# A change to a kernel

A Trainium2 kernel in raw Bass. Each change is traced through the code before it is run; then its result is given, and at the end why.

## The inputs

From the reference program:

~~~python
kernel_name = 'mk_decoder_preln_d1_seqx_r4_97a3f2'
~~~

The reference program's inputs, by name, type and shape:

~~~text
x: float32 [32, 112, 256]
ctx_1024: float32 [32, 375, 256]
L0_attn_wq: float32 [256, 8, 128]
L0_attn_wk: float32 [256, 8, 128]
L0_attn_wv: float32 [256, 8, 128]
L0_attn_wo: float32 [8, 128, 256]
L0_ffn_w1: float32 [1024, 256]
L0_ffn_b1: float32 [1024]
L0_ffn_w2: float32 [256, 1024]
L0_ffn_b2: float32 [256]
~~~

## The kernel

This version passes the check below. Parts that the changes do not touch are left out, as marked.

~~~python
from contextlib import ExitStack
from typing import Any, NamedTuple
import numpy as np
import concourse.bass as bass
from concourse import mybir
F32 = mybir.dt.float32
F16 = mybir.dt.float16
F32R = mybir.dt.float32r
BF16 = mybir.dt.bfloat16
I16 = mybir.dt.int16
ACT = mybir.ActivationFunctionType
ALU = mybir.AluOpType
AX_X = mybir.AxisListType.X
P = 128
BANK = 512
SLOTS = 4
UNROLL = 4
LN_EPS, RMS_EPS = 1e-5, 1e-6
QK_SCALE = 1.0 / 128.0
QK_LIFT = 32.0
GELU_C0 = float(np.sqrt(2.0 / np.pi))
GELU_C1 = GELU_C0 * 0.044715
ACT_FRAC, W_FRAC = 16.0, 64.0
Q_MIN, Q_MAX = -128.0, 127.0
ROTARY_BASE = 2500
# ... lines 26 to 28 left out
    def plus(self, d):
        return Batch(self.base, self.off + d)
    def inside(self, total):
        return not isinstance(self.base, int) or 0 <= self.base + self.off < total
    def has(self, d):
        return not isinstance(self.base, int) or self.base + self.off - d >= 0
FIRST, SECOND, THIRD = Batch(0, -1), Batch(0, 0), Batch(0, 1)
def done(j):
    return j.base + j.off + 1
def half(j, n):
    return (j.base + j.off) * 2 + n + 1
def landed(j):
    return j.base * (16 // SLOTS) + 16 * (j.off // SLOTS) + 16
def decoder_layer(nc, x, ctx_rows, wq, wk, wv, wo, w1, b1, w2, b2, tables, out):
    B, T, M = x.shape
    S = ctx_rows.shape[1]
    _, H, D = wq.shape
    HD = H * D
    F = w1.shape[0]
    MC = M // P
    FC = F // P
    SC = 3
    SP = S // SC
    HH = H // 2
    HALF = D // 2
    VW = D + 1
    OH = BANK // VW
    assert S == SC * SP and D == P and HH * T <= BANK and SP <= P and B % UNROLL == 0 and UNROLL % SLOTS == 0
    with ExitStack() as stack:
        def sb(name, shape, dt=F32):
            return stack.enter_context(nc.sbuf_tensor(name, shape, dt))
        def sem(name):
            return stack.enter_context(nc.semaphore(name))
        ident = sb("ident", [P, P])
        ident_b = sb("ident_b", [P, P], BF16)
        cos_t = sb("cos_t", [T, D])
        sin_t = sb("sin_t", [T, D])
# ... lines 66 to 78 left out
        on = place[0:T, 5 * HD:6 * HD]
# ... lines 80 to 98 left out
        rstd = [sb(f"rstd{n}", [T, 1]) for n in range(3)]
        wait_cell = sb("wait_cell", [1, 3])
        pool_cell = sb("pool_cell", [1, 1])
        xn1 = sb("xn1", [T, M])
        xnT_hi = sb("xnT_hi", [P, MC, T], F32R)
        xnT_lo = sb("xnT_lo", [P, MC, T], F32R)
        qk = sb("qk", [T, 2, HD])
        sq = sb("sq", [T, 2, HD])
        turn_c = sb("turn_c", [T, 2, HD])
        turn_s = sb("turn_s", [T, 2, HD])
        ss = sb("ss", [T, 2, H])
        ms = sb("ms", [T, 2, H])
        rms = sb("rms", [T, 2, H])
        qkn = sb("qkn", [T, 2, HD])
        qkT_hi = sb("qkT_hi", [P, 2, H * T], F16)
        qkT_lo = sb("qkT_lo", [P, 2, H * T], F16)
        v_sb = sb("v_sb", [T, H, VW])
        rden = sb("rden", [T, H])
        oT_hi = sb("oT_hi", [P, H, T], F32R)
        oT_lo = sb("oT_lo", [P, H, T], F32R)
# ... lines 119 to 138 left out
        psum = stack.enter_context(nc.psum_tensor("psum", [P, 8, BANK], F32))
        def bank(n, width, dt=F32):
            return psum[:, n, 0:width] if dt == F32 else psum[:, n, :].bitcast(dt)[:, 0:width]
        qT_ps, kT_ps = psum[:, 0:2, 0:HH * T], psum[:, 2:4, 0:HH * T]
        q_ps, k_ps, v_ps = psum[0:T, 4:6, :], psum[0:T, 2:4, :], psum[0:T, 0:2, :]
        s_ps = psum[0:T, 0:2, 0:HH * T]
        o_ps = psum[0:T, 4:7, 0:OH * VW]
# ... lines 146 to 168 left out
        xnT_hi_done, q_copied, q_squared, k_copied, k_squared, v_copied, qT_hi_done, kT_hi_done = map(sem, (
            "xnT_hi_done", "q_copied", "q_squared", "k_copied", "k_squared", "v_copied", "qT_hi_done", "kT_hi_done"))
# ... lines 171 to 177 left out
        xn1_done, xnT_lo_done, q_summed, k_summed, q_cos_done, k_cos_done, q_sin_done, k_sin_done, q_turned, k_turned = map(sem, (
            "xn1_done", "xnT_lo_done", "q_summed", "k_summed", "q_cos_done", "k_cos_done", "q_sin_done", "k_sin_done", "q_turned", "k_turned"))
        q_ms_done, k_ms_done, q_rms_done, k_rms_done, q_normed, k_normed, rden_done, on_done = map(sem, (
            "q_ms_done", "k_ms_done", "q_rms_done", "k_rms_done", "q_normed", "k_normed", "rden_done", "on_done"))
# ... lines 182 to 187 left out
        N_TABLES = 3
        qk_summed, qk_turned = (q_summed, k_summed), (q_turned, k_turned)
        cos_done, sin_done = (q_cos_done, k_cos_done), (q_sin_done, k_sin_done)
        qk_ms_done, qk_rms_done, qk_normed = (q_ms_done, k_ms_done), (q_rms_done, k_rms_done), (q_normed, k_normed)
        qk_copied, qk_squared = (q_copied, k_copied), (q_squared, k_squared)
# ... lines 193 to 206 left out
        def _(sp):
            def load_x(j):
                sp.dma_start(x_in[:, j.off % SLOTS, :], x_at(j)).then_inc(x_landed[j.off % SLOTS], 16)
            def load_ctx(j):
                sp.dma_start(ctx_in[:, j.off % 2], ctx_at(j)).then_inc(ctx_landed[j.off % SLOTS], 16)
            def x_at(j):
                return x[bass.ds(j.base + j.off, 1)].rearrange("o t m -> (o t) m")
            def ctx_at(j):
                return ctx_rows[bass.ds(j.base + j.off, 1)].rearrange("o (p c) m -> (o p) c m", c=SC)
            load_x(Batch(0, 0))
            for src, dst in ((tables[0:P, 0:P], ident[:, :]), (tables[P:P + T, 0:D], cos_t[:, :]),
                             (tables[P + T:P + 2 * T, 0:D], sin_t[:, :])):
                sp.dma_start(dst, src).then_inc(table_in, 16)
            for n, w in enumerate((wq, wk, wv)):
                for c in range(MC):
# ... lines 222 to 224 left out
            sp.dma_start(b1_raw[:, :], b1.rearrange("(p c) -> p c", c=FC)).then_inc(b_in, 16)
            sp.dma_start(b2_raw[:, :], b2.rearrange("(o f) -> o f", o=1).broadcast_to([T, M])).then_inc(b_in, 16)
            load_ctx(Batch(0, 0))
            sp.wait_ge(w_lo_done, 3 * MC)
# ... lines 229 to 255 left out
        def _(pool):
            pool.memset(nhalf[:, :], -0.5).then_inc(const_done, 1)
            pool.memset(ln_eps[:, :], LN_EPS).then_inc(const_done, 1)
            pool.memset(rms_eps[:, :], RMS_EPS / QK_LIFT ** 2).then_inc(const_done, 1)
            pool.memset(v_sb[:, :, D:VW], 1.0).then_inc(const_done, 1)
            pool.memset(pool_cell[:, :], 0.0).then_inc(const_done, 1)
            pool.wait_ge(const_done, 5)
            pool.wait_ge(table_in, 16 * N_TABLES)
            def carry_wait():
                pool.tensor_tensor(pool_cell[:, :], pool_cell[:, :], pool_cell[:, :], ALU.mult)
            def root(n, j):
                if n < 2:
                    pool.wait_ge(mv_done[n], done(j))
                    pool.tensor_tensor(ve[n][:, :], mv[n][:, 1:2], ln_eps[:, :], ALU.add).then_inc(ve_done[n], 1)
                pool.wait_ge(ve_done[n], done(j))
                pool.tensor_tensor(rstd[n][:, :], ve[n][:, :], nhalf[:, 0:1], ALU.pow).then_inc(rstd_done[n], 1)
            def rms_root(w, j):
                pool.wait_ge(qk_summed[w], done(j))
                pool.tensor_tensor(ms[:, w, :], ss[:, w, :], rms_eps[:, :], ALU.add).then_inc(qk_ms_done[w], 1)
                pool.wait_ge(qk_ms_done[w], done(j))
                pool.tensor_tensor(rms[:, w, :], ms[:, w, :], nhalf[:, 0:H], ALU.pow).then_inc(qk_rms_done[w], 1)
            def turn_sin(w, j):
                pool.wait_ge(qk_copied[w], done(j))
                halves = qk[:, w, :].rearrange("t (h two f) -> t h two f", two=2, f=HALF)[:, :, ::-1, :]
                table = sin_t[:, :].rearrange("t (two f) -> t two f", two=2).unsqueeze(1).broadcast_to([T, H, 2, HALF])
                pool.tensor_tensor(turn_s[:, w, :].rearrange("t (h two f) -> t h two f", two=2, f=HALF),
                                   halves, table, ALU.mult).then_inc(sin_done[w], 1)
            def turn_cos_k(j):
                pool.wait_ge(k_copied, done(j))
                pool.tensor_tensor(turn_c[:, 1, :].rearrange("t (h d) -> t h d", h=H),
                                   qk[:, 1, :].rearrange("t (h d) -> t h d", h=H),
                                   cos_t[:, :].unsqueeze(1).broadcast_to([T, H, D]), ALU.mult).then_inc(k_cos_done, 1)
            def split_g(j):
                pool.wait_ge(g_hi_done, done(j))
                pool.tensor_tensor(g_lo[:, :, :].rearrange("s c t -> s (c t)"), g[:, :],
                                   g_hi[:, :, :].rearrange("s c t -> s (c t)").bitcast(F32),
                                   ALU.subtract).then_inc(g_lo_done, 1)
            def split_ctx(j):
                pool.wait_ge(ctx_hi_done, done(j))
                pool.tensor_tensor(ctx_lo[:, :, :], ctx_in[:, j.off % 2], ctx_hi[:, :, :].bitcast(F32),
                                   ALU.subtract).then_inc(ctx_lo_done, 1)
            def add_b2(j):
                pool.wait_ge(x3_done, done(j))
                pool.tensor_tensor(x3b[:, :], x3[:, :], b2_rows[:, :], ALU.add).then_inc(x3b_done, 1)
            def mask_later_keys(j):
                pool.wait_ge(exp_done, done(j))
                carry_wait()
                p = p_sb.rearrange("k (h t) -> k h t", h=H)
                pool.affine_select(out=p, in_=p, compare_op=ALU.is_ge, fill=0.0, base=0,
                                   pattern=[[0, H], [1, T]], channel_multiplier=-1).then_inc(p_done, 1)
            def body(i):
                a, b, c, d, n, m = i, i.plus(-1), i.plus(-2), i.plus(-3), i.plus(1), i.plus(2)
                A, B_, C, D_, N, M_ = (j.inside(B) for j in (a, b, c, d, n, m))
                if i is FIRST:
                    root(0, n)
                if A:
                    turn_sin(0, a)
                if B_:
                    mask_later_keys(b)
                if A:
                    rms_root(0, a)
                if C:
                    split_g(c)
                if A:
                    turn_sin(1, a)
                    if i is not SECOND:
                        turn_cos_k(a)
                if C:
                    root(2, c)
                if A:
                    rms_root(1, a)
                if B_:
                    split_ctx(b)
                if C:
                    add_b2(c)
# ... lines 331 to 336 left out
        def _(dve):
            def fixed(out_, in_):
                return dve.tensor_scalar(out_, in_, Q_MAX, Q_MIN, ALU.min, ALU.max)
            dve.wait_ge(table_in, 16 * N_TABLES)
            dve.tensor_copy(ident_b[:, :], ident[:, :]).then_inc(ident_b_done, 1)
            def layer_stats(*norms):
                for n, rows, j in norms:
                    dve.bn_stats(stat[n][:, :], rows).then_inc(stat_done[n], 1)
                for n, rows, j in norms:
# ... lines 346 to 348 left out
                    if n == 2:
                        dve.wait_ge(mv_done[n], done(j))
                        dve.tensor_scalar(ve[n][:, :], mv[n][:, 1:2], LN_EPS, 1.0 / ACT_FRAC ** 2,
                                          ALU.add, ALU.mult).then_inc(ve_done[n], 1)
            def x_rows(j):
                return 0, x_in[:, j.off % SLOTS, :], j
            def x2_rows(j):
                return 1, x2[:, j.off % 2, :], j
            def wait_x(j):
                dve.wait_ge(x_landed[j.off % SLOTS], landed(j))
            def normalise_x(j):
                dve.wait_ge(rstd_done[0], done(j))
                dve.tensor_scalar(xn1[:, :], x_in[:, j.off % SLOTS, :], mv[0][:, 0:1], rstd[0][:, 0:1],
                                  ALU.subtract, ALU.mult).then_inc(xn1_done, 1)
            def split_xnT(j):
                dve.wait_ge(xnT_hi_done, done(j))
                dve.tensor_tensor(xnT_lo[:, :, :].rearrange("p c t -> p (c t)"), xnT_ps,
                                  xnT_hi[:, :, :].rearrange("p c t -> p (c t)").bitcast(F32),
                                  ALU.subtract).then_inc(xnT_lo_done, 1)
            def split_projection(n):
                for c in range(MC):
                    dve.wait_ge(w_hi_done, n * MC + c + 1)
                    dve.tensor_tensor(wqkv_lo[:, c, n, :], w_raw[:, c, n, :], wqkv_hi[:, c, n, :].bitcast(F32),
                                      ALU.subtract).then_inc(w_lo_done, 1)
            def clip_weights(n):
                dve.wait_ge(w_int_done, n + 1)
                fixed((w1_q, w2_q)[n], (w1_int[:, :, :], w2_int)[n]).then_inc(w_q_done, 1)
            def fixed_biases():
                dve.wait_ge(b_in, 32)
                dve.tensor_scalar(b1_int[:, :], b1_raw[:, :], W_FRAC, None, ALU.mult).then_inc(b_int_done, 1)
                dve.tensor_scalar(b2_int[:, :], b2_raw[:, :], W_FRAC, None, ALU.mult).then_inc(b_int_done, 1)
                dve.wait_ge(b_int_done, 2)
                fixed(b1_clip[:, :], b1_int[:, :]).then_inc(b_clip_done, 1)
                fixed(b2_clip[:, :], b2_int[:, :]).then_inc(b_clip_done, 1)
                dve.wait_ge(b_clip_done, 2)
                dve.tensor_scalar(b1_col[:, :], b1_clip[:, :], ACT_FRAC / W_FRAC, None, ALU.mult).then_inc(b_done, 1)
                dve.tensor_scalar(b2_rows[:, :], b2_clip[:, :], 1.0 / W_FRAC, None, ALU.mult).then_inc(b_done, 1)
            def split_wo():
                dve.wait_ge(wo_done, 1)
                dve.tensor_tensor(wo_lo[:, :, :], wo_raw, wo_hi[:, :, :].bitcast(F32), ALU.subtract).then_inc(wo_done, 1)
            def normalise_x2(j):
                dve.wait_ge(rstd_done[1], done(j))
                dve.tensor_scalar(xn2[:, :], x2[:, j.off % 2, :], mv[1][:, 0:1], rstd[1][:, 0:1],
                                  ALU.subtract, ALU.mult).then_inc(xn2_done, 1)
            def sum_squares(w, j, hs=slice(0, H)):
                dve.wait_ge(qk_squared[w], done(j))
                return dve.tensor_reduce(ss[:, w, hs], heads(sq[:, w, :])[:, hs, :], AX_X, ALU.add)
            def heads(ap):
                return ap.rearrange("t (h d) -> t h d", h=H)
            def turn_cos(w, j):
                dve.wait_ge(qk_copied[w], done(j))
                dve.tensor_tensor(heads(turn_c[:, w, :]), heads(qk[:, w, :]),
                                  cos_t[:, :].unsqueeze(1).broadcast_to([T, H, D]), ALU.mult).then_inc(cos_done[w], 1)
            def turn(w, j):
                dve.wait_ge(cos_done[w], done(j))
                dve.wait_ge(sin_done[w], done(j))
                dve.tensor_tensor(turn_c[:, w, :], turn_c[:, w, :], turn_s[:, w, :], ALU.add).then_inc(qk_turned[w], 1)
            def normalise_qk(w, j):
                dve.wait_ge(qk_turned[w], done(j))
                dve.wait_ge(qk_rms_done[w], done(j))
                dve.tensor_tensor(heads(qkn[:, w, :]), heads(turn_c[:, w, :]),
                                  rms[:, w, :].unsqueeze(2).broadcast_to([T, H, D]), ALU.mult).then_inc(qk_normed[w], 1)
            def gelu_inner(j):
                dve.wait_ge(h_squared, done(j))
                dve.scalar_tensor_tensor(out=h_t[:, :], in0=h_sq[:, :], scalar=GELU_C0, in1=h_ps,
                                         op0=ALU.add, op1=ALU.mult).then_inc(h_u_done, 1)
            def gelu_outer(j):
                dve.wait_ge(tanh_done, done(j))
                dve.scalar_tensor_tensor(out=g[:, :], in0=h_t[:, :], scalar=1.0,
                                         in1=h_ps, op0=ALU.add, op1=ALU.mult).then_inc(g_done, 1)
            def normalise_o(j):
                dve.wait_ge(o_ready, done(j))
                full = H // OH
                rest = H - full * OH
                parts = ((o_ps[:, 0:full, :], slice(0, full * OH), full, OH),
                         (o_ps[:, full:full + 1, 0:rest * VW], slice(full * OH, H), 1, rest))
                for ps, hs, nb, nh in parts:
                    v = ps.rearrange("t b (h e) -> t b h e", e=VW)
                    dve.reciprocal(rden[:, hs].rearrange("t (b h) -> t b h", b=nb).unsqueeze(3),
                                   v[:, :, :, D:VW]).then_inc(rden_done, 1)
                dve.wait_ge(rden_done, 2 * done(j))
                for ps, hs, nb, nh in parts:
                    v = ps.rearrange("t b (h e) -> t b h e", e=VW)
                    dst = on[:, hs.start * D:hs.stop * D].rearrange("t (b h d) -> t b h d", b=nb, h=nh)
                    r = rden[:, hs].rearrange("t (b h) -> t b h", b=nb).unsqueeze(3).broadcast_to([T, nb, nh, D])
                    last = dve.tensor_tensor(dst, v[:, :, :, 0:D], r, ALU.mult)
                last.then_inc(on_done, 1)
            def residual_ctx(j):
                dve.wait_ge(ctxout_ready, done(j))
                dve.scalar_tensor_tensor(out=x3[:, :], in0=ctx_ps, scalar=0.5, in1=x2[:, j.off % 2, :],
                                         op0=ALU.mult, op1=ALU.add).then_inc(x3_done, 1)
                dve.wait_ge(x3_done, done(j))
                layer_stats((2, x3[:, :], j))
            def quantise_x3(j):
                dve.wait_ge(rstd_done[2], done(j))
                dve.tensor_scalar(xq_int[:, :], x3[:, :], mv[2][:, 0:1], rstd[2][:, 0:1],
                                  ALU.subtract, ALU.mult).then_inc(xq_int_done, 1)
                dve.wait_ge(xq_int_done, done(j))
                fixed(xq[:, :], xq_int[:, :]).then_inc(xq_done, 1)
            def split_qkT(w, j):
                dve.wait_ge((qT_hi_done, kT_hi_done)[w], done(j))
                dve.tensor_tensor(qkT_lo[:, w, :].rearrange("p (b n) -> p b n", b=2), (qT_ps, kT_ps)[w],
                                  qkT_hi[:, w, :].rearrange("p (b n) -> p b n", b=2),
                                  ALU.subtract).then_inc((qT_lo_done, kT_lo_done)[w], 1)
            def split_oT(n, j):
                dve.wait_ge(oT_hi_done, half(j, n))
                hs = slice(n * HH, (n + 1) * HH)
                dve.tensor_tensor(oT_lo[:, hs, :].rearrange("p h t -> p (h t)"), oT_ps[:, n, :],
                                  oT_hi[:, hs, :].rearrange("p h t -> p (h t)").bitcast(F32),
                                  ALU.subtract).then_inc(oT_lo_done, 1)
            def clip_hidden(j):
                for n in range(2):
                    dve.wait_ge(f_int_done, half(j, n))
                    dve.tensor_scalar(f_q[:, n * FC // 2:(n + 1) * FC // 2, :].rearrange("p c t -> p (c t)"),
                                      f_int[:, n * FC // 2 * T:(n + 1) * FC // 2 * T], Q_MAX, None,
                                      ALU.min).then_inc(f_q_done, 1)
            def residual_attention(j):
                dve.wait_ge(y_ready, done(j))
                dve.tensor_tensor(x2[:, j.off % 2, :], y_ps, x_in[:, j.off % SLOTS, :], ALU.add).then_inc(x2_done, 1)
            def residual_out(j):
                dve.wait_ge(f2_ready, done(j))
                dve.wait_ge(x3b_done, done(j))
                if j.has(SLOTS):
                    dve.wait_ge(out_stored[j.off % SLOTS], landed(j.plus(-SLOTS)))
                dve.scalar_tensor_tensor(out=y_out[:, j.off % SLOTS, :], in0=f2_ps, scalar=1.0 / (ACT_FRAC * W_FRAC),
                                         in1=x3b[:, :], op0=ALU.mult, op1=ALU.add).then_inc(out_done, 1)
            def body(i):
                a, b, c, d, n, m = i, i.plus(-1), i.plus(-2), i.plus(-3), i.plus(1), i.plus(2)
                A, B_, C, D_, N, M_ = (j.inside(B) for j in (a, b, c, d, n, m))
# ... lines 478 to 485 left out
                if i is FIRST:
                    wait_x(n)
                    layer_stats(x_rows(n))
                if i is THIRD:
                    fixed_biases()
                if i is FIRST:
                    normalise_x(n)
                    split_xnT(n)
                    split_projection(0)
                    split_projection(1)
                    split_projection(2)
                if A:
                    turn_cos(0, a)
                if N and i is not FIRST:
                    normalise_x(n)
                if A:
                    sum_squares(0, a).then_inc(q_summed, 1)
                if i is THIRD:
                    split_wo()
                if C:
                    gelu_inner(c)
                    gelu_outer(c)
                if A:
                    turn(0, a)
                if i is SECOND:
                    split_xnT(n)
                if A:
                    normalise_qk(0, a)
                if B_:
                    normalise_o(b)
                if C:
                    residual_ctx(c)
                if A:
                    sum_squares(1, a, slice(0, HH))
                if B_:
                    split_oT(0, b)
                if C:
                    quantise_x3(c)
                if A:
                    sum_squares(1, a, slice(HH, H)).then_inc(k_summed, 1)
                if i is SECOND:
                    turn_cos(1, a)
                    clip_weights(0)
                if B_:
                    split_oT(1, b)
                if A:
                    turn(1, a)
                if N and i is not FIRST and i is not SECOND:
                    split_xnT(n)
                if A:
                    normalise_qk(1, a)
                if C:
                    clip_hidden(c)
                if i is SECOND:
                    clip_weights(1)
                if B_:
                    residual_attention(b)
# ... lines 543 to 550 left out
        def _(act):
            def copy(dst, src):
                return act.activation(dst, src, ACT.Copy)
            def split_projections():
                split_xnT(Batch(0, 0))
                for n in range(3):
                    for c in range(MC):
                        act.wait_ge(qkv_in[n * MC + c], 16)
                        copy(wqkv_hi[:, c, n, :], w_raw[:, c, n, :]).then_inc(w_hi_done, 1)
            def round_weights():
                for landed_, rounded, raw in ((w1_in, w1_int[:, :, :], w1_raw), (w2_in, w2_int, w2_raw)):
                    act.wait_ge(landed_, 16)
                    act.activation(rounded, raw, ACT.Copy, scale=W_FRAC).then_inc(w_int_done, 1)
            def split_wo():
                act.wait_ge(wo_in, 16)
                copy(wo_hi[:, :, :], wo_raw).then_inc(wo_done, 1)
            def copy_wT(n):
                act.wait_ge(wT_ready, n + 1)
                dst = (w1T[:, :, :, :].rearrange("p m c f -> p m (c f)"),
                       w2T[:, :, :].rearrange("p (b c) m -> p b (c m)", b=2))[n]
                copy(dst, psum[:, 6:8, :].bitcast(BF16)).then_inc(wT_copied, 1)
            def split_qkT(w, j):
                act.wait_ge((qT_ready, kT_ready)[w], done(j))
                copy(qkT_hi[:, w, :].rearrange("p (b n) -> p b n", b=2),
                     (qT_ps, kT_ps)[w]).then_inc((qT_hi_done, kT_hi_done)[w], 1)
            def copy_qk(w, j):
                act.wait_ge((q_ready, k_ready)[w], done(j))
                copy(qk[:, w, :].rearrange("t (b n) -> t b n", b=2), (q_ps, k_ps)[w]).then_inc(qk_copied[w], 1)
            def square_qk(w, j):
                act.activation(sq[:, w, :].rearrange("t (b n) -> t b n", b=2), (q_ps, k_ps)[w],
                               ACT.Square, scale=1.0 / (D ** 0.5 * QK_LIFT)).then_inc(qk_squared[w], 1)
            def copy_xn2T(j):
                act.wait_ge(xn2T_ready, done(j))
                copy(xn2T[:, :, :].rearrange("p c t -> p (c t)"), xn2T_ps).then_inc(xn2T_copied, 1)
            def softmax_exp(j):
                act.wait_ge(s_ready, done(j))
                act.activation(p_sb[:, :].rearrange("k (b n) -> k b n", b=2), s_ps, ACT.Exp,
                               scale=QK_SCALE / QK_LIFT ** 2).then_inc(exp_done, 1)
            def square_h(j):
                act.wait_ge(h_ready, done(j))
                act.activation(h_sq[:, :], h_ps, ACT.Square, scale=GELU_C1 ** 0.5).then_inc(h_squared, 1)
            def tanh_h(j):
                act.wait_ge(h_u_done, done(j))
                act.activation(h_t[:, :], h_t[:, :], ACT.Tanh).then_inc(tanh_done, 1)
            def split_g(j):
                act.wait_ge(g_done, done(j))
                copy(g_hi[:, :, :].rearrange("s c t -> s (c t)"), g[:, :]).then_inc(g_hi_done, 1)
            def split_ctx(j):
                act.wait_ge(ctx_landed[j.off % SLOTS], landed(j))
                if j.has(1):
                    act.wait_ge(ctxout_ready, done(j.plus(-1)))
                copy(ctx_hi[:, :, :], ctx_in[:, j.off % 2]).then_inc(ctx_hi_done, 1)
            def copy_v(n, j):
                act.wait_ge(v_ready, half(j, n))
                copy(v_sb[:, n * HH:(n + 1) * HH, 0:D],
                     v_ps[:, n, :].rearrange("t (h d) -> t h d", d=D)).then_inc(v_copied, 1)
            def split_oT(n, j):
                act.wait_ge(oT_ready, half(j, n))
                copy(oT_hi[:, n * HH:(n + 1) * HH, :].rearrange("p h t -> p (h t)"),
                     oT_ps[:, n, :]).then_inc(oT_hi_done, 1)
            def copy_xqT(j):
                act.wait_ge(xqT_ready, done(j))
                copy(xqT[:, :, :].rearrange("p c t -> p (c t)"), xqT_ps).then_inc(xqT_copied, 1)
            def hidden(j):
                for c in range(FC):
                    if c % (FC // 2) == 0:
                        act.wait_ge(f_ready, half(j, c // (FC // 2)))
                    last = act.activation(f_int[:, c * T:(c + 1) * T],
                                          f_ps[:, c // (FC // 2), (c % (FC // 2)) * T:(c % (FC // 2) + 1) * T],
                                          ACT.Relu, bias=b1_col[:, c:c + 1], scale=1.0 / W_FRAC)
                    if c % (FC // 2) == FC // 2 - 1:
                        last.then_inc(f_int_done, 1)
            def copy_ctxT(j):
                act.wait_ge(ctxT_ready, done(j))
                copy(ctxT[:, :, :], ctxT_ps).then_inc(ctxT_copied, 1)
            def split_xnT(j):
                act.wait_ge(xnT_ready, done(j))
                copy(xnT_hi[:, :, :].rearrange("p c t -> p (c t)"), xnT_ps).then_inc(xnT_hi_done, 1)
            def body(i):
                a, b, c, d, n, m = i, i.plus(-1), i.plus(-2), i.plus(-3), i.plus(1), i.plus(2)
                A, B_, C, D_, N, M_ = (j.inside(B) for j in (a, b, c, d, n, m))
                if i is FIRST:
                    split_projections()
                if B_:
                    split_qkT(0, b)
                if i is THIRD:
                    split_wo()
                if B_:
                    split_qkT(1, b)
                if i is THIRD:
                    copy_wT(0)
                if A:
                    copy_qk(0, a)
                if C:
                    copy_xn2T(c)
                if A:
                    square_qk(0, a)
                if B_:
                    softmax_exp(b)
                if C:
                    square_h(c)
                if C:
                    tanh_h(c)
                if i is THIRD:
                    copy_wT(1)
                if C:
                    split_g(c)
                if A:
                    copy_qk(1, a)
                if B_:
                    copy_ctxT(b)
                if A:
                    square_qk(1, a)
                if B_:
                    split_ctx(b)
                if B_:
                    split_oT(0, b)
                if A:
                    copy_v(0, a)
                if B_:
                    split_oT(1, b)
                if C:
                    copy_xqT(c)
                if N and i is not FIRST:
                    split_xnT(n)
                if A:
                    copy_v(1, a)
                if C:
                    if isinstance(c.base, int) and c.base + c.off == 0:
                        act.wait_ge(b_done, 2)
                    hidden(c)
                if i is SECOND:
                    round_weights()
            iterations(act, body)
        @block.tensor
        def _(pe):
            def split_products(dst, pairs, first=True, last=True):
                terms = [(lh, rh) for l, r in pairs for lh, rh in ((l[0], r[0]), (l[0], r[1]), (l[1], r[0]))]
                for k, (lh, rh) in enumerate(terms):
                    product = pe.matmul(dst, lh, rh, start=first and k == 0, stop=last and k == len(terms) - 1)
                return product
            def transpose_w1():
                pe.wait_ge(ident_b_done, 1)
                pe.wait_ge(w_q_done, 1)
                for m in range(MC):
                    for c in range(FC):
                        last = pe.transpose(psum[:, 6 + m, :].bitcast(BF16)[:, c * P:(c + 1) * P],
                                            w1_q[:, c, m * P:(m + 1) * P], ident_b[:, :])
                last.then_inc(wT_ready, 1)
            def transpose_w2():
                pe.wait_ge(w_q_done, 2)
                pe.wait_ge(wT_copied, 1)
                for c in range(FC):
                    for m in range(MC):
                        at = (c % (FC // 2)) * M + m * P
                        last = pe.transpose(psum[:, 6 + c // (FC // 2), :].bitcast(BF16)[:, at:at + P],
                                            w2_q[:, m, :].rearrange("o (p c) -> o c p", c=FC)[:, c, :], ident_b[:, :])
                last.then_inc(wT_ready, 1)
            def project(w, j, ps, ready, only=None):
                for group in ([only] if only is not None else range(HD // BANK),):
                    for c in range(MC):
                        if i_first(j):
                            pe.wait_ge(w_lo_done, w * MC + c + 1)
                        for left, rights in ((xnT_hi, (wqkv_hi, wqkv_lo)), (xnT_lo, (wqkv_hi,))):
                            for n in group:
                                for right in rights:
                                    last = pe.matmul(ps[:, n, :], left[:, c, :], right[:, c, w, n * BANK:(n + 1) * BANK],
                                                     start=c == 0 and left is xnT_hi and right is wqkv_hi,
                                                     stop=c == MC - 1 and left is xnT_lo)
                    last.then_inc(ready, 1)
            def transpose_qk(w, j):
                pe.wait_ge(qk_normed[w], done(j))
                for h in range(H):
                    last = pe.transpose((qT_ps, kT_ps)[w][:, h // HH, (h % HH) * T:(h % HH + 1) * T],
                                        qkn[:, w, h * D:(h + 1) * D], ident[0:T, 0:T])
                last.then_inc((qT_ready, kT_ready)[w], 1)
            def scores(j):
                pe.wait_ge(qT_lo_done, done(j))
                pe.wait_ge(kT_lo_done, done(j))
                for h in range(H):
                    at = slice(h * T, (h + 1) * T)
                    last = split_products(s_ps[:, h // HH, (h % HH) * T:(h % HH + 1) * T],
                                          [((qkT_hi[:, 1, at], qkT_lo[:, 1, at]), (qkT_hi[:, 0, at], qkT_lo[:, 0, at]))])
                last.then_inc(s_ready, 1)
            def weigh_values(j):
                pe.wait_ge(p_done, done(j))
                pe.wait_ge(v_copied, half(j, 1))
                for h in range(H):
                    at = (h % OH) * VW
                    last = pe.matmul(o_ps[:, h // OH, at:at + VW], p_sb[:, h * T:(h + 1) * T], v_sb[:, h, :],
                                     start=h % OH == 0, stop=h % OH == OH - 1 or h == H - 1, skip_group_check=True)
                last.then_inc(o_ready, 1)
            def transpose_o(j):
                pe.wait_ge(on_done, done(j))
                for h in range(H):
                    last = pe.transpose(oT_ps[:, h // HH, (h % HH) * T:(h % HH + 1) * T],
                                        on[:, h * D:(h + 1) * D], ident[0:T, 0:T])
                    if h % HH == HH - 1:
                        last.then_inc(oT_ready, 1)
            def project_out(heads, j):
                if i_first(j):
                    pe.wait_ge(wo_done, 2)
                for h in heads:
                    if h % HH == 0:
                        pe.wait_ge(oT_lo_done, half(j, h // HH))
                    last = split_products(y_ps, [((oT_hi[:, h, :], oT_lo[:, h, :]), (wo_hi[:, h, :], wo_lo[:, h, :]))],
                                          first=h == 0, last=h == H - 1)
                if h == H - 1:
                    last.then_inc(y_ready, 1)
            def i_first(j):
                return isinstance(j.base, int) and j.base + j.off == 0
            def transpose_rows(dst, src, ready):
                for c in range(MC):
                    last = pe.transpose(dst[:, c * T:(c + 1) * T], src[:, c * P:(c + 1) * P], ident[0:T, 0:T])
                last.then_inc(ready, 1)
            def transpose_ctx(j):
                pe.wait_ge(ctx_landed[j.off % SLOTS], landed(j))
                for m in range(MC):
                    for c in range(SC):
                        last = pe.transpose(ctxT_ps[:, m, c * SP:(c + 1) * SP],
                                            ctx_in[:, j.off % 2, c, m * P:(m + 1) * P], ident[0:SP, 0:SP])
                last.then_inc(ctxT_ready, 1)
            def ctx_hidden(j):
                pe.wait_ge(xn2T_copied, done(j))
                pe.wait_ge(ctxT_copied, done(j))
                for c in range(SC):
                    for m in range(MC):
                        last = pe.matmul(h_ps[:, c * T:(c + 1) * T], ctxT[:, m, c * SP:(c + 1) * SP], xn2T[:, m, :],
                                         start=m == 0, stop=m == MC - 1)
                last.then_inc(h_ready, 1)
            def ctx_out(j):
                pe.wait_ge(g_lo_done, done(j))
                pe.wait_ge(ctx_lo_done, done(j))
                last = split_products(ctx_ps, [((g_hi[:, c, :], g_lo[:, c, :]), (ctx_hi[:, c, :], ctx_lo[:, c, :]))
                                               for c in range(SC)])
                last.then_inc(ctxout_ready, 1)
            def transpose_xq(j):
                pe.wait_ge(xq_done, done(j))
                for m in range(MC):
                    last = pe.transpose(xqT_ps[:, m * T:(m + 1) * T], xq[:, m * P:(m + 1) * P], ident_b[0:T, 0:T])
                last.then_inc(xqT_ready, 1)
            def hidden_units(j):
                pe.wait_ge(xqT_copied, done(j))
                for c in range(FC):
                    dst = f_ps[:, c // (FC // 2), (c % (FC // 2)) * T:(c % (FC // 2) + 1) * T]
                    for m in range(MC):
                        last = pe.matmul(dst, w1T[:, m, c, :], xqT[:, m, :], start=m == 0, stop=m == MC - 1)
                    if c % (FC // 2) == FC // 2 - 1:
                        last.then_inc(f_ready, 1)
            def out_units(j):
                for c in range(FC):
                    if c % (FC // 2) == 0:
                        pe.wait_ge(f_q_done, half(j, c // (FC // 2)))
                    last = pe.matmul(f2_ps, f_q[:, c, :], w2T[:, c, :], start=c == 0, stop=c == FC - 1)
                last.then_inc(f2_ready, 1)
            def body(i):
                a, b, c, d, n, m = i, i.plus(-1), i.plus(-2), i.plus(-3), i.plus(1), i.plus(2)
                A, B_, C, D_, N, M_ = (j.inside(B) for j in (a, b, c, d, n, m))
                if i is FIRST:
                    pe.wait_ge(table_in, 16 * N_TABLES)
                if A:
                    pe.wait_ge(xnT_lo_done, done(a))
                if B_ and i is not THIRD:
                    pe.wait_ge(v_copied, half(b, 1))
                    transpose_qk(0, b)
                    transpose_qk(1, b)
                if i is THIRD:
                    pe.wait_ge(q_squared, done(b))
                if A:
                    if a.has(3):
                        pe.wait_ge(f_int_done, half(a.plus(-3), 1))
                    project(0, a, q_ps, q_ready)
                if i is THIRD:
                    pe.wait_ge(v_copied, half(b, 1))
                    transpose_qk(0, b)
                    transpose_w1()
                    pe.wait_ge(k_squared, done(b))
                    transpose_qk(1, b)
                if D_:
                    out_units(d)
                if C:
                    pe.wait_ge(xn2_done, done(c))
                    transpose_rows(xn2T_ps, xn2, xn2T_ready)
                if B_:
                    scores(b)
                if i is THIRD:
                    transpose_w2()
                if C:
# ... lines 839 to 841 left out
                if A:
                    project(1, a, k_ps, k_ready)
                if B_:
                    pe.wait_ge(exp_done, done(b))
                    transpose_ctx(b)
                if B_:
                    if A:
                        pe.wait_ge(q_squared, done(a))
                    if i is THIRD:
                        pe.wait_ge(wT_copied, 2)
                    weigh_values(b)
                if C:
                    ctx_out(c)
                if A:
                    if B_:
                        pe.wait_ge(ctxT_copied, done(b))
                    project(2, a, v_ps, v_ready, only=0)
                if B_:
                    if A:
                        pe.wait_ge(k_squared, done(a))
                    transpose_o(b)
                if A:
                    project(2, a, v_ps, v_ready, only=1)
                if N:
                    pe.wait_ge(xn1_done, done(n))
                    if A:
                        pe.wait_ge(v_copied, half(a, 0))
                    transpose_rows(xnT_ps, xn1, xnT_ready)
                if B_:
                    project_out(range(0, HH // 2), b)
                if C:
                    transpose_xq(c)
# ... lines 874 to 881 left out
    half = D // 2
# ... lines 883 to 890 left out
def kernel(x, ctx_1024, L0_attn_wq, L0_attn_wk, L0_attn_wv, L0_attn_wo, L0_ffn_w1, L0_ffn_b1, L0_ffn_w2, L0_ffn_b2):
# ... lines 892 to 898 left out
    args = [nc.dram_tensor(n, a.shape, mybir.dt.from_np(a.dtype), kind="ExternalInput").ap() for n, a in arrays.items()]
    out = nc.dram_tensor("out_y", x.shape, F32, kind="ExternalOutput").ap()
# ... lines 901 to 904 left out
~~~

## The check

Each version is built for the chip and then run in the instruction-level simulator with its race detector on. The run must end, and the outputs must be finite and agree with the reference within bounds. A version can fail by a data race, a semaphore race, a deadlock, NaN or inf, wrong values, a read of memory that it has not written, or a refusal by the build. The simulator fills memory that was never written with NaN and refuses most reads of bytes that still belong to an earlier tile.

## Change 1, to the kernel above

~~~diff
--- before.py
+++ after.py
@@ -102,7 +102,6 @@
         xn1 = sb("xn1", [T, M])
         xnT_hi = sb("xnT_hi", [P, MC, T], F32R)
         xnT_lo = sb("xnT_lo", [P, MC, T], F32R)
-        qk = sb("qk", [T, 2, HD])
         sq = sb("sq", [T, 2, HD])
         turn_c = sb("turn_c", [T, 2, HD])
         turn_s = sb("turn_s", [T, 2, HD])
@@ -274,17 +273,6 @@
                 pool.tensor_tensor(ms[:, w, :], ss[:, w, :], rms_eps[:, :], ALU.add).then_inc(qk_ms_done[w], 1)
                 pool.wait_ge(qk_ms_done[w], done(j))
                 pool.tensor_tensor(rms[:, w, :], ms[:, w, :], nhalf[:, 0:H], ALU.pow).then_inc(qk_rms_done[w], 1)
-            def turn_sin(w, j):
-                pool.wait_ge(qk_copied[w], done(j))
-                halves = qk[:, w, :].rearrange("t (h two f) -> t h two f", two=2, f=HALF)[:, :, ::-1, :]
-                table = sin_t[:, :].rearrange("t (two f) -> t two f", two=2).unsqueeze(1).broadcast_to([T, H, 2, HALF])
-                pool.tensor_tensor(turn_s[:, w, :].rearrange("t (h two f) -> t h two f", two=2, f=HALF),
-                                   halves, table, ALU.mult).then_inc(sin_done[w], 1)
-            def turn_cos_k(j):
-                pool.wait_ge(k_copied, done(j))
-                pool.tensor_tensor(turn_c[:, 1, :].rearrange("t (h d) -> t h d", h=H),
-                                   qk[:, 1, :].rearrange("t (h d) -> t h d", h=H),
-                                   cos_t[:, :].unsqueeze(1).broadcast_to([T, H, D]), ALU.mult).then_inc(k_cos_done, 1)
             def split_g(j):
                 pool.wait_ge(g_hi_done, done(j))
                 pool.tensor_tensor(g_lo[:, :, :].rearrange("s c t -> s (c t)"), g[:, :],
@@ -308,18 +296,12 @@
                 A, B_, C, D_, N, M_ = (j.inside(B) for j in (a, b, c, d, n, m))
                 if i is FIRST:
                     root(0, n)
-                if A:
-                    turn_sin(0, a)
                 if B_:
                     mask_later_keys(b)
                 if A:
                     rms_root(0, a)
                 if C:
                     split_g(c)
-                if A:
-                    turn_sin(1, a)
-                    if i is not SECOND:
-                        turn_cos_k(a)
                 if C:
                     root(2, c)
                 if A:
@@ -396,18 +378,25 @@
             def heads(ap):
                 return ap.rearrange("t (h d) -> t h d", h=H)
             def turn_cos(w, j):
-                dve.wait_ge(qk_copied[w], done(j))
-                dve.tensor_tensor(heads(turn_c[:, w, :]), heads(qk[:, w, :]),
-                                  cos_t[:, :].unsqueeze(1).broadcast_to([T, H, D]), ALU.mult).then_inc(cos_done[w], 1)
+                dve.wait_ge(qk_squared[w], done(j))
+                dve.tensor_tensor(turn_c[:, w, :].rearrange("t (b h d) -> t b h d", b=2, d=D),
+                                  (q_ps, k_ps)[w].rearrange("t b (h d) -> t b h d", d=D),
+                                  cos_t[:, :].unsqueeze(1).unsqueeze(1).broadcast_to([T, 2, HH, D]),
+                                  ALU.mult).then_inc(cos_done[w], 1)
+            def turn_sin(w, j):
+                halves = (q_ps, k_ps)[w].rearrange("t b (h two f) -> t (b h) two f", two=2, f=HALF)[:, :, ::-1, :]
+                table = sin_t[:, :].rearrange("t (two f) -> t two f", two=2).unsqueeze(1).broadcast_to([T, H, 2, HALF])
+                dve.tensor_tensor(turn_s[:, w, :].rearrange("t (h two f) -> t h two f", two=2, f=HALF),
+                                  halves, table, ALU.mult).then_inc(sin_done[w], 1)
             def turn(w, j):
                 dve.wait_ge(cos_done[w], done(j))
                 dve.wait_ge(sin_done[w], done(j))
                 dve.tensor_tensor(turn_c[:, w, :], turn_c[:, w, :], turn_s[:, w, :], ALU.add).then_inc(qk_turned[w], 1)
-            def normalise_qk(w, j):
-                dve.wait_ge(qk_turned[w], done(j))
-                dve.wait_ge(qk_rms_done[w], done(j))
-                dve.tensor_tensor(heads(qkn[:, w, :]), heads(turn_c[:, w, :]),
-                                  rms[:, w, :].unsqueeze(2).broadcast_to([T, H, D]), ALU.mult).then_inc(qk_normed[w], 1)
+            def normalise_k(j):
+                dve.wait_ge(k_turned, done(j))
+                dve.wait_ge(k_rms_done, done(j))
+                dve.tensor_tensor(heads(qkn[:, 1, :]), heads(turn_c[:, 1, :]),
+                                  rms[:, 1, :].unsqueeze(2).broadcast_to([T, H, D]), ALU.mult).then_inc(k_normed, 1)
             def gelu_inner(j):
                 dve.wait_ge(h_squared, done(j))
                 dve.scalar_tensor_tensor(out=h_t[:, :], in0=h_sq[:, :], scalar=GELU_C0, in1=h_ps,
@@ -416,23 +405,14 @@
                 dve.wait_ge(tanh_done, done(j))
                 dve.scalar_tensor_tensor(out=g[:, :], in0=h_t[:, :], scalar=1.0,
                                          in1=h_ps, op0=ALU.add, op1=ALU.mult).then_inc(g_done, 1)
-            def normalise_o(j):
+            def invert_sums(j):
                 dve.wait_ge(o_ready, done(j))
                 full = H // OH
                 rest = H - full * OH
-                parts = ((o_ps[:, 0:full, :], slice(0, full * OH), full, OH),
-                         (o_ps[:, full:full + 1, 0:rest * VW], slice(full * OH, H), 1, rest))
-                for ps, hs, nb, nh in parts:
-                    v = ps.rearrange("t b (h e) -> t b h e", e=VW)
+                for ps, hs, nb in ((o_ps[:, 0:full, :], slice(0, full * OH), full),
+                                   (o_ps[:, full:full + 1, 0:rest * VW], slice(full * OH, H), 1)):
                     dve.reciprocal(rden[:, hs].rearrange("t (b h) -> t b h", b=nb).unsqueeze(3),
-                                   v[:, :, :, D:VW]).then_inc(rden_done, 1)
-                dve.wait_ge(rden_done, 2 * done(j))
-                for ps, hs, nb, nh in parts:
-                    v = ps.rearrange("t b (h e) -> t b h e", e=VW)
-                    dst = on[:, hs.start * D:hs.stop * D].rearrange("t (b h d) -> t b h d", b=nb, h=nh)
-                    r = rden[:, hs].rearrange("t (b h) -> t b h", b=nb).unsqueeze(3).broadcast_to([T, nb, nh, D])
-                    last = dve.tensor_tensor(dst, v[:, :, :, 0:D], r, ALU.mult)
-                last.then_inc(on_done, 1)
+                                   ps.rearrange("t b (h e) -> t b h e", e=VW)[:, :, :, D:VW]).then_inc(rden_done, 1)
             def residual_ctx(j):
                 dve.wait_ge(ctxout_ready, done(j))
                 dve.scalar_tensor_tensor(out=x3[:, :], in0=ctx_ps, scalar=0.5, in1=x2[:, j.off % 2, :],
@@ -496,23 +476,26 @@
                     split_projection(2)
                 if A:
                     turn_cos(0, a)
+                    turn_sin(0, a)
                 if N and i is not FIRST:
                     normalise_x(n)
+                if C:
+                    gelu_inner(c)
                 if A:
                     sum_squares(0, a).then_inc(q_summed, 1)
                 if i is THIRD:
                     split_wo()
                 if C:
-                    gelu_inner(c)
                     gelu_outer(c)
-                if A:
-                    turn(0, a)
                 if i is SECOND:
                     split_xnT(n)
                 if A:
-                    normalise_qk(0, a)
-                if B_:
-                    normalise_o(b)
+                    turn(0, a)
+                    turn_cos(1, a)
+                if B_:
+                    invert_sums(b)
+                if A:
+                    turn_sin(1, a)
                 if C:
                     residual_ctx(c)
                 if A:
@@ -524,7 +507,6 @@
                 if A:
                     sum_squares(1, a, slice(HH, H)).then_inc(k_summed, 1)
                 if i is SECOND:
-                    turn_cos(1, a)
                     clip_weights(0)
                 if B_:
                     split_oT(1, b)
@@ -533,7 +515,7 @@
                 if N and i is not FIRST and i is not SECOND:
                     split_xnT(n)
                 if A:
-                    normalise_qk(1, a)
+                    normalise_k(a)
                 if C:
                     clip_hidden(c)
                 if i is SECOND:
@@ -573,10 +555,8 @@
                 act.wait_ge((qT_ready, kT_ready)[w], done(j))
                 copy(qkT_hi[:, w, :].rearrange("p (b n) -> p b n", b=2),
                      (qT_ps, kT_ps)[w]).then_inc((qT_hi_done, kT_hi_done)[w], 1)
-            def copy_qk(w, j):
+            def square_qk(w, j):
                 act.wait_ge((q_ready, k_ready)[w], done(j))
-                copy(qk[:, w, :].rearrange("t (b n) -> t b n", b=2), (q_ps, k_ps)[w]).then_inc(qk_copied[w], 1)
-            def square_qk(w, j):
                 act.activation(sq[:, w, :].rearrange("t (b n) -> t b n", b=2), (q_ps, k_ps)[w],
                                ACT.Square, scale=1.0 / (D ** 0.5 * QK_LIFT)).then_inc(qk_squared[w], 1)
             def copy_xn2T(j):
@@ -608,6 +588,19 @@
                 act.wait_ge(oT_ready, half(j, n))
                 copy(oT_hi[:, n * HH:(n + 1) * HH, :].rearrange("p h t -> p (h t)"),
                      oT_ps[:, n, :]).then_inc(oT_hi_done, 1)
+            def normalise_o(n, j):
+                act.wait_ge(rden_done, 2 * done(j))
+                for h in range(n * HH, (n + 1) * HH):
+                    last = act.activation(on[:, h * D:(h + 1) * D], o_ps[:, h // OH, (h % OH) * VW:(h % OH) * VW + D],
+                                          ACT.Copy, scale=rden[:, h:h + 1])
+                last.then_inc(on_done, 1)
+            def normalise_q(j):
+                act.wait_ge(q_turned, done(j))
+                act.wait_ge(q_rms_done, done(j))
+                for h in range(H):
+                    last = act.activation(qkn[:, 0, h * D:(h + 1) * D], turn_c[:, 0, h * D:(h + 1) * D],
+                                          ACT.Copy, scale=rms[:, 0, h:h + 1])
+                last.then_inc(q_normed, 1)
             def copy_xqT(j):
                 act.wait_ge(xqT_ready, done(j))
                 copy(xqT[:, :, :].rearrange("p c t -> p (c t)"), xqT_ps).then_inc(xqT_copied, 1)
@@ -640,11 +633,9 @@
                 if i is THIRD:
                     copy_wT(0)
                 if A:
-                    copy_qk(0, a)
+                    square_qk(0, a)
                 if C:
                     copy_xn2T(c)
-                if A:
-                    square_qk(0, a)
                 if B_:
                     softmax_exp(b)
                 if C:
@@ -656,13 +647,13 @@
                 if C:
                     split_g(c)
                 if A:
-                    copy_qk(1, a)
+                    square_qk(1, a)
                 if B_:
                     copy_ctxT(b)
-                if A:
-                    square_qk(1, a)
-                if B_:
-                    split_ctx(b)
+                    normalise_o(0, b)
+                    normalise_o(1, b)
+                if A:
+                    normalise_q(a)
                 if B_:
                     split_oT(0, b)
                 if A:
@@ -675,6 +666,8 @@
                     split_xnT(n)
                 if A:
                     copy_v(1, a)
+                if B_:
+                    split_ctx(b)
                 if C:
                     if isinstance(c.base, int) and c.base + c.off == 0:
                         act.wait_ge(b_done, 2)
@@ -741,8 +734,9 @@
                                      start=h % OH == 0, stop=h % OH == OH - 1 or h == H - 1, skip_group_check=True)
                 last.then_inc(o_ready, 1)
             def transpose_o(j):
-                pe.wait_ge(on_done, done(j))
                 for h in range(H):
+                    if h % HH == 0:
+                        pe.wait_ge(on_done, half(j, h // HH))
                     last = pe.transpose(oT_ps[:, h // HH, (h % HH) * T:(h % HH + 1) * T],
                                         on[:, h * D:(h + 1) * D], ident[0:T, 0:T])
                     if h % HH == HH - 1:
@@ -815,7 +809,7 @@
                     transpose_qk(0, b)
                     transpose_qk(1, b)
                 if i is THIRD:
-                    pe.wait_ge(q_squared, done(b))
+                    pe.wait_ge(q_sin_done, done(b))
                 if A:
                     if a.has(3):
                         pe.wait_ge(f_int_done, half(a.plus(-3), 1))
@@ -824,7 +818,7 @@
                     pe.wait_ge(v_copied, half(b, 1))
                     transpose_qk(0, b)
                     transpose_w1()
-                    pe.wait_ge(k_squared, done(b))
+                    pe.wait_ge(k_sin_done, done(b))
                     transpose_qk(1, b)
                 if D_:
                     out_units(d)
@@ -846,7 +840,7 @@
                     transpose_ctx(b)
                 if B_:
                     if A:
-                        pe.wait_ge(q_squared, done(a))
+                        pe.wait_ge(q_sin_done, done(a))
                     if i is THIRD:
                         pe.wait_ge(wT_copied, 2)
                     weigh_values(b)
@@ -858,7 +852,7 @@
                     project(2, a, v_ps, v_ready, only=0)
                 if B_:
                     if A:
-                        pe.wait_ge(k_squared, done(a))
+                        pe.wait_ge(k_sin_done, done(a))
                     transpose_o(b)
                 if A:
                     project(2, a, v_ps, v_ready, only=1)
~~~

### Trace

1. Hunks in diff order.
- Allocation: SBUF `qk` [T, 2, HD] goes away.
- Pool helpers: `turn_sin` and `turn_cos_k` go, with their waits on `qk_copied[w]` and `k_copied` and their increments of `sin_done` and `k_cos_done`.
- Pool body: the calls to both go.
- DVE `turn_cos` waits `qk_squared[w]` and reads PSUM `q_ps` (banks 4-5) or `k_ps` (banks 2-3). New DVE `turn_sin` reads the same banks and increments `sin_done[w]`. `normalise_qk` becomes `normalise_k`.
- DVE `normalise_o` becomes `invert_sums`: reciprocals only, two `rden_done` increments.
- DVE body: `turn_cos(0)`, `turn_sin(0)`, `gelu_inner` earlier, then `split_xnT(n)` on SECOND, then `turn(0)`, `turn_cos(1)`, `invert_sums(b)`, `turn_sin(1)`.
- ACT: `copy_qk` goes and `square_qk` takes its wait. New `normalise_o(n, j)` reads `o_ps` (banks 4-6) and `rden`, and increments `on_done`. New `normalise_q` reads `turn_c`, `rms` and writes `qkn[:, 0]`.
- ACT body: both new calls stand before `split_oT(0, b)`; `split_ctx(b)` moves after `copy_v(1, a)`.
- PE: `transpose_o` waits `on_done` by halves; four waits on `q_squared`/`k_squared` become waits on `q_sin_done`/`k_sin_done`.

2. Shapes. `HD` covers two banks of 512, so HD = 1024, H = 8, HH = 4, HALF = 64, VW = 129, OH = 3. `turn_cos` uses [T, 2, 4, 128] on all three operands. In `turn_sin`, `t (b h) two f` merges b and h: bank stride 512 equals 4 heads times 128, so the merge is regular. The reversal is a negative step inside a partition. DVE takes one PSUM input in each of these instructions, and the table is in SBUF. The Trainium skill's PSUM page allows one PSUM tensor input for VectorE, so both are legal there.

3. ACT operands. `normalise_o` copies [T, 128] fp32 from PSUM with `scale=rden[:, h:h + 1]`. Head 5 reads bank 5, column 258, and head 7 reads bank 6, column 129: inside the banks. The Trainium skill's ScalarE page allows a per-partition pointer scale. `rden` is ready because of `act.wait_ge(rden_done, 2 * done(j))`, and each batch gives exactly two increments. This closes.

4. Do writers overrun the new PSUM reads? The next PE writer of banks 4-5 in a middle trip is `weigh_values(b)`, behind `pe.wait_ge(q_sin_done, done(a))`. `turn_sin(0)` follows `turn_cos(0)` on the FIFO DVE. Banks 2-3 are next written by `transpose_o(b)` behind `k_sin_done`. On THIRD, `project(0, a)` waits `q_sin_done, done(b)` and `transpose_qk(1, b)` waits `k_sin_done, done(b)`. ACT squares finish before DVE reads, through `dve.wait_ge(qk_squared[w], done(j))`. These places are ordered.

5. `on_done` counts. ACT adds 2 per batch. For batch 0, PE waits half(0,0) = 1 before head 0 and half(0,1) = 2 before head 4. The next `q_ps` writes follow on PE after the wait for 2, so ACT's reads of `o_ps` have ended. Consistent.

6. New blocking waits on ACT. The question is whether `normalise_q`, with `act.wait_ge(q_turned, done(j))`, can hold back something that DVE needs before `turn(0)`. Take FIRST: batch -1, A false, n = 0. ACT runs `split_projections`, whose `split_xnT(Batch(0, 0))` brings `xnT_hi_done` to 1. DVE's `split_xnT(0)` waits done = 1 and passes. ACT's later `split_xnT(n)` is skipped by `i is not FIRST`.

7. Take SECOND: a = 0, n = 1, B_ and C false. DVE runs `turn_cos(0, 0)`, `turn_sin(0, 0)`, `normalise_x(1)`, `sum_squares(0, 0)`, and then
`if i is SECOND: split_xnT(n)`.
That begins with `dve.wait_ge(xnT_hi_done, done(j))`, with done(1) = 2. The semaphore stands at 1. Only afterwards comes `if A: turn(0, a)`, which is the sole increment of `q_turned`.

8. ACT on SECOND runs `square_qk(0, 0)`, `square_qk(1, 0)`, and then `normalise_q(0)`, which waits `q_turned >= 1`. The calls `copy_v(0, a)` and `split_xnT(n)` stand after it. The second increment of `xnT_hi_done` comes only from that `split_xnT(1)`. So DVE waits for ACT's increment, and ACT waits for DVE's increment.

9. Could another instruction raise either semaphore? `qk_turned` is incremented only in DVE `turn`; index 0 is `turn(0, ...)`, called once in the body, after the SECOND branch. `xnT_hi_done` is incremented only in ACT `split_xnT`. The partly left-out DVE body lines stand before the FIRST block, so they do not lie between the two calls, and ACT's body is printed whole. The queues of both engines are strict FIFO in the Trainium skill's tensor-engine page, so neither later call can overtake its blocked predecessor.

10. The PE side adds a second arm to the same knot. PE produces `xnT_ps` for n = 1 after `pe.wait_ge(v_copied, half(a, 0))`, but `copy_v(0, 0)` also stands behind `normalise_q(0)` on ACT. In the version before, `turn(0, a)` preceded `split_xnT(n)` on DVE and ACT had no wait on `q_turned`, so neither arm existed.

11. Remaining places. `split_ctx` later on ACT: it waits `ctxout_ready` for c, which PE raises before `transpose_o`, and Pool's `split_ctx(b)` still waits `ctx_hi_done`; PE's `ctx_out` needs that batch only one trip later. In a middle trip, DVE's `split_xnT(n)` comes after `turn(0, a)` and `turn(1, a)`, so `normalise_q` is released there. The fault belongs to SECOND alone. `iterations` is left out, but the branches `i is SECOND` serve the first batch, and the body cannot compute batch 0 otherwise.

12. Forecast. The operands are legal, the new PSUM reads are covered by `q_sin_done` and `k_sin_done`, and no race appears before the stop. The cycle in steps 7 and 8 holds on every schedule: DVE stays at `xnT_hi_done >= 2` and ACT stays at `q_turned >= 1`, in the trip for batch 0. A hang is expected before any output is compared.

Verdict before the run: it deadlocks (chance of passing: 3 in 100).

### Result

The version deadlocked.

~~~text
DeadlockException: Deadlock detected!
simulate(): machine quiescent with 22 timeline(s) still parked — deadlock:
  core 0 I-1592: parked on SemWait { wait: SyncWait { sync_type: semaphore, id: 191, ant_name: Some("q_turned"), wait_mode: sem_ge_imm, wait_value: Some(1), wait_reg: None }, receive_overhead_ns: 4 }
  core 0 I-244: parked on SemWait { wait: SyncWait { sync_type: semaphore, id: 186, ant_name: Some("k_summed"), wait_mode: sem_ge_imm, wait_value: Some(1), wait_reg: None }, receive_overhead_ns: 35 }
  core 0 I-2491: parked on SemWait { wait: SyncWait { sync_type: semaphore, id: 157, ant_name: Some("v_copied"), wait_mode: sem_ge_imm, wait_value: Some(1), wait_reg: None }, receive_overhead_ns: 29 }
[cut]
~~~

## Trying a fix

Steps 7, 8 and 10 found it: `I-1592` on `q_turned` 1 is ACT's `normalise_q(0)`. `v_copied` 1 is PE before `xnT_ps`, and `k_summed` 1 is Pool's `rms_root(1, 0)`, both downstream. DVE must issue `turn(0, a)` before its SECOND `split_xnT(n)`.

~~~diff
--- before.py
+++ after.py
@@ -488,9 +488,9 @@
                 if C:
                     gelu_outer(c)
+                if A:
+                    turn(0, a)
+                    turn_cos(1, a)
                 if i is SECOND:
                     split_xnT(n)
-                if A:
-                    turn(0, a)
-                    turn_cos(1, a)
                 if B_:
                     invert_sums(b)
~~~

`turn(0, 0)` releases `normalise_q(0)`, then `copy_v(0, 0)`, PE's transposes and ACT's `split_xnT(1)`, so DVE's wait for 2 can end. `turn_cos(1, 0)` needs only `k_squared`, raised on ACT before `normalise_q(0)`. Each semaphore keeps its count and no space is added. What remains is a hidden fault in later trips: the new ACT reads of `rden`, `turn_c` and `o_ps` look ordered, but left-out aliases and waits cannot be checked. Chance of passing: 86 in 100.

The patched version passed the check.

The run confirms that no cycle is left in the trip for batch 0 and that later trips pass in the simulator; the patched version was not run on a chip. The patch cures the fault. It gives up the early place of `split_xnT(n)`, which now also follows `turn_cos(1, a)`. The try's "must issue" is too strong: calling ACT's `normalise_q(a)` after its `split_xnT(n)` would also break this cycle, though no run tried that.

## Why change 1 failed

A wait may not stand ahead of the instruction that its own producer first waits for, when each engine takes its queue in order. The rule comes from the code's waits plus the in-order ACT and DVE queues. Before the change, DVE called `turn(0, a)` ahead of `split_xnT(n)`, and ACT had no wait on that result. A chip would hang too (not run).

The trace in hindsight. The forecast was right, by the real cause; steps 7 and 8 decided it. The head positions in step 3, 258 and 129, recount correctly.

Step 4 rests partly on left-out lines: it names the "next PE writer of banks 4-5" and of banks 2-3, but the banks of `oT_ps`, `xn2T_ps` and others are not printed. Step 9 places the left-out DVE lines before the FIRST block. Others follow `residual_attention(b)`; neither group lies between the two calls, so its conclusion stands.

The first result confirms the ACT wait and the PE arm of step 10. DVE's own wait on `xnT_hi_done` is not among the printed lines of the cut message; it follows from the code, and the pass after the reordering agrees with it. It does not test later trips; the pass of the patched version does, in the simulator.

To carry over. When work moved to another engine adds a wait on another engine's result, follow both in-order queues through every kind of trip, the special first trips included. See whether the producer first waits, directly or through a third engine, for something the consumer issues after the new wait.
